# A change to a kernel

A Trainium2 kernel in Tile for eight cores. Each change is traced through the code before it is run; then its result is given, and at the end why.

## The inputs

From the reference program:

~~~python
kernel_name = 'mk_sandwich_d1_jaxref_r8_c62636'
~~~

The reference program's inputs, by name, type and shape, before any split over the cores:

~~~text
L0_attn_x: bfloat16 [16, 512, 128]
L0_attn_W_q: bfloat16 [128, 128]
L0_attn_b_q: bfloat16 [128]
L0_attn_W_k: bfloat16 [128, 128]
L0_attn_b_k: bfloat16 [128]
L0_attn_W_v: bfloat16 [128, 128]
L0_attn_b_v: bfloat16 [128]
L0_attn_W_o: bfloat16 [128, 128]
L0_attn_b_o: bfloat16 [128]
L0_attn_rel_k_table: bfloat16 [5, 8]
L0_attn_rel_v_table: bfloat16 [5, 8]
L0_ffn_router_w: bfloat16 [8, 128]
L0_ffn_router_bias: bfloat16 [8]
L0_ffn_sw1: bfloat16 [128, 256]
L0_ffn_sw3: bfloat16 [128, 256]
L0_ffn_sw2: bfloat16 [256, 128]
L0_ffn_ew1: bfloat16 [8, 128, 128]
L0_ffn_ew2: bfloat16 [8, 128, 128]
~~~

## The kernel

This version passes the check below.

~~~python
import concourse.bass as bass
from concourse import mybir
FP32 = mybir.dt.float32
BF = mybir.dt.bfloat16
AF = mybir.ActivationFunctionType
ALU = mybir.AluOpType
AX = mybir.AxisListType
H = 16
NE = 8
SCALE = 8.0 ** -0.5
EPS = 1e-5
def input_shard_spec():
    return {"L0_attn_x": (("core_a", "core_b", "hbm"), None, None)}
def kernel(tc, ins, outs):
    nc = tc.nc
    out = outs[0]
    g = {k.replace("L0_attn_", "").replace("L0_ffn_", ""): v for k, v in ins.items()}
    from contextlib import ExitStack
    with ExitStack() as st:
        cpool = st.enter_context(tc.sbuf_pool(name="const", bufs=1))
        wk = st.enter_context(tc.sbuf_pool(name="work", bufs=2))
        ppool = st.enter_context(tc.sbuf_pool(name="probs", bufs=4))
        big = st.enter_context(tc.psum_pool(name="big", bufs=2))
        accp = st.enter_context(tc.psum_pool(name="accp", bufs=2))
        misc = st.enter_context(tc.psum_pool(name="misc", bufs=2))
        def C(shape, dt, name):
            return cpool.tile(shape, dt, name=name)
        xt = C([128, 8, 128], BF, "xt")
        xv = g["x"][:, :, :].rearrange("b (t p) d -> p b t d", p=128)
        for lo, n in ((0, 2), (2, 2), (4, 4)):
            nc.sync.dma_start(out=xt[:, lo:lo + n, :], in_=xv[:, lo // 4, lo % 4:lo % 4 + n, :])
        xt2 = C([128, 4, 2, 128], BF, "xt2")
        w = {}
        for n, q in (("W_q", nc.scalar), ("W_k", nc.scalar), ("W_v", nc.sync)):
            w[n] = C([128, 128], BF, n)
            q.dma_start(out=w[n][:], in_=g[n][:, :])
        rows = C([11, 128], BF, "rows")
        nc.sync.dma_start(out=rows[8:9, :], in_=g["b_q"][:].unsqueeze(0))
        nc.sync.dma_start(out=rows[9:10, :], in_=g["b_k"][:].unsqueeze(0))
        nc.scalar.dma_start(out=rows[10:11, :], in_=g["b_v"][:].unsqueeze(0))
        nc.scalar.dma_start(out=rows[0:8, :], in_=g["router_w"][:, :])
        tabs = C([10, 8], BF, "tabs")
        nc.sync.dma_start(out=tabs[0:5, :], in_=g["rel_k_table"][:, :])
        nc.sync.dma_start(out=tabs[5:10, :], in_=g["rel_v_table"][:, :])
        bv_rep = C([128, 128], BF, "bv_rep")
        nc.scalar.dma_start(out=bv_rep[:], in_=g["b_v"][:].partition_broadcast(128))
        rv0_rep = C([128, 8], BF, "rv0_rep")
        nc.scalar.dma_start(out=rv0_rep[:], in_=g["rel_v_table"][0, :].partition_broadcast(128))
        w["W_o"] = C([128, 128], BF, "W_o")
        nc.sync.dma_start(out=w["W_o"][:], in_=g["W_o"][:, :])
        bo_rep = C([128, 128], BF, "bo_rep")
        nc.sync.dma_start(out=bo_rep[:], in_=g["b_o"][:].partition_broadcast(128))
        rb_rep = C([128, NE], BF, "rb_rep")
        nc.sync.dma_start(out=rb_rep[:], in_=g["router_bias"][:].partition_broadcast(128))
        sw1 = C([128, 256], BF, "sw1")
        nc.sync.dma_start(out=sw1[:], in_=g["sw1"][:, :])
        sw3 = C([128, 256], BF, "sw3")
        nc.sync.dma_start(out=sw3[:], in_=g["sw3"][:, :])
        sw2 = C([128, 2, 128], BF, "sw2")
        nc.sync.dma_start(out=sw2[:], in_=g["sw2"][:, :].rearrange("(c p) d -> p c d", p=128))
        ew1 = C([128, NE, 128], BF, "ew1")
        nc.sync.dma_start(out=ew1[:], in_=g["ew1"][:, :, :].rearrange("e p h -> p e h"))
        ew2 = C([128, NE, 128], BF, "ew2")
        nc.sync.dma_start(out=ew2[:], in_=g["ew2"][:, :, :].rearrange("e p h -> p e h"))
        nc.sync.dma_start(out=xt2[:], in_=g["x"][:, :, :].rearrange("b (u p i) d -> p (b u) i d", u=2, p=128, i=2))
        ident = C([128, 128], BF, "ident")
        nc.gpsimd.memset(ident[:], 0.0)
        nc.gpsimd.affine_select(out=ident[:], in_=ident[:], pattern=[[-1, 128]], compare_op=ALU.not_equal,
                                fill=1.0, base=0, channel_multiplier=1)
        identf = C([128, 128], FP32, "identf")
        nc.gpsimd.tensor_copy(out=identf[:], in_=ident[:])
        neghalf = C([128, 8], FP32, "neghalf")
        nc.gpsimd.memset(neghalf[:], -0.5)
        hm = C([128, H], FP32, "hm")
        nc.gpsimd.memset(hm[:], 1.0)
        nc.gpsimd.affine_select(out=hm[:], in_=hm[:], pattern=[[-8, H]], compare_op=ALU.is_ge,
                                fill=0.0, base=0, channel_multiplier=1)
        nc.gpsimd.affine_select(out=hm[:], in_=hm[:], pattern=[[8, H]], compare_op=ALU.is_ge,
                                fill=0.0, base=7, channel_multiplier=-1)
        bones = C([128, H, 8], BF, "bones")
        nc.gpsimd.tensor_copy(out=bones[:], in_=hm[:].unsqueeze(2).to_broadcast([128, H, 8]))
        pnum = C([128, H, 9], BF, "pnum")
        nc.gpsimd.memset(pnum[:], 0.0)
        nc.gpsimd.affine_select(out=pnum[:, :, 0:8], in_=pnum[:, :, 0:8], pattern=[[-8, H], [-1, 8]],
                                compare_op=ALU.not_equal, fill=1.0, base=0, channel_multiplier=1)
        pden = C([128, H, 9], BF, "pden")
        nc.gpsimd.memset(pden[:], 0.0)
        nc.gpsimd.tensor_scalar(out=pden[:, :, 8], in0=hm[:], scalar1=0.125, scalar2=0.0, op0=ALU.mult, op1=ALU.add)
        vaug = C([128, 8, H, 9], BF, "vaug")
        nc.gpsimd.memset(vaug[:, :, :, 8:9], 1.0)
        sel = C([128, NE, 128], BF, "sel")
        nc.gpsimd.memset(sel[:], 0.0)
        nc.gpsimd.affine_select(out=sel[:], in_=sel[:], pattern=[[-1, NE], [0, 128]], compare_op=ALU.not_equal,
                                fill=1.0, base=0, channel_multiplier=1)
        ones = C([128, 128], BF, "ones")
        nc.gpsimd.memset(ones[:], 1.0)
        comb = []
        for i in range(2):
            c = C([128, 2, 128], BF, f"comb{i}")
            nc.gpsimd.memset(c[:], 0.0)
            comb.append(c)
        bos = C([128, 128], BF, "bos")
        nc.gpsimd.tensor_scalar(out=bos[:], in0=bo_rep[:], scalar1=1.0 / 128, scalar2=0.0, op0=ALU.mult, op1=ALU.add)
        sw2h = C([128, 2, 128], BF, "sw2h")
        nc.gpsimd.tensor_scalar(out=sw2h[:], in0=sw2[:], scalar1=0.5, scalar2=0.0, op0=ALU.mult, op1=ALU.add)
        vb = C([128, H, 8], FP32, "vb")
        nc.gpsimd.tensor_tensor(out=vb[:], in0=bv_rep[:].rearrange("p (h d) -> p h d", d=8),
                                in1=rv0_rep[:].unsqueeze(1).to_broadcast([128, H, 8]), op=ALU.add)
        rb = C([128, NE], FP32, "rb")
        nc.gpsimd.tensor_copy(out=rb[:], in_=rb_rep[:])
        tabx = C([10, H, 8], BF, "tabx")
        nc.vector.tensor_copy(out=tabx[:], in_=tabs[:].unsqueeze(1).to_broadcast([10, H, 8]))
        ps_c = misc.tile([128, 32], FP32, name="ps_c", tag="m")
        nc.tensor.matmul(ps_c[:, 0:11], lhsT=rows[0:11, :], rhs=ident[0:11, 0:11], start=True, stop=True)
        nc.tensor.matmul(ps_c[:, 16:26], lhsT=tabx[:].rearrange("p h d -> p (h d)"),
                         rhs=ident[0:10, 0:10], start=True, stop=True)
        cols = C([128, 32], FP32, "cols")
        nc.vector.tensor_copy(out=cols[:, 0:11], in_=ps_c[:, 0:11])
        nc.vector.tensor_copy(out=cols[:, 16:26], in_=ps_c[:, 16:26])
        rwT = C([128, NE], FP32, "rwT")
        nc.vector.tensor_copy(out=rwT[:], in_=cols[:, 0:8])
        kb3 = C([128, 3], FP32, "kb3")
        nc.vector.tensor_scalar(out=kb3[:], in0=cols[:, 16:19], scalar1=cols[:, 9:10], scalar2=None, op0=ALU.add)
        vb3 = C([128, 3], FP32, "vb3")
        nc.vector.tensor_scalar(out=vb3[:], in0=cols[:, 21:24], scalar1=cols[:, 10:11], scalar2=None, op0=ALU.add)
        kd = C([128, 3], FP32, "kd")
        nc.vector.tensor_scalar(out=kd[:], in0=cols[:, 16:19], scalar1=cols[:, 16:17], scalar2=None, op0=ALU.subtract)
        def rstd_of(mv, n, name):
            ve = wk.tile([128, n], FP32, name=name + "_ve")
            nc.vector.tensor_scalar(out=ve[:], in0=mv[:, :, 1], scalar1=EPS, scalar2=None, op0=ALU.add)
            r = wk.tile([128, n], FP32, name=name + "_r")
            nc.gpsimd.tensor_tensor(out=r[:], in0=ve[:], in1=neghalf[:, 0:n], op=ALU.pow)
            return r
        def ln_stats(srcs, name):
            n = len(srcs)
            stt = wk.tile([128, n, 6], FP32, name=name + "_st")
            mv = wk.tile([128, n, 2], FP32, name=name + "_mv")
            for i, s in enumerate(srcs):
                nc.vector.bn_stats(out=stt[:, i, :], in_=s)
            for i in range(n):
                nc.vector.bn_aggr(out=mv[:, i, :], in_=stt[:, i, :])
            return mv, rstd_of(mv, n, name)
        xnT = C([128, 2, 512], BF, "xnT")
        QT = C([128, 2, 512], BF, "QT")
        K0 = C([128, 2, 512], BF, "K0")
        kpad = [C([128, H, 512], BF, f"kpad{b}") for b in range(2)]
        nc.gpsimd.memset(kpad[1][:], 0.0)
        numT = C([128, 2, 512], BF, "numT")
        denT = C([128, 2, 512], BF, "denT")
        def head(b, t0, nt):
            n, lo = 128 * nt, 128 * t0
            mv, r = ln_stats([xt[:, 4 * b + t0 + i, :] for i in range(nt)], "ln1")
            xn = wk.tile([128, nt, 128], BF, name="xn")
            for i in range(nt):
                nc.vector.tensor_scalar(out=xn[:, i, :], in0=xt[:, 4 * b + t0 + i, :], scalar1=mv[:, i, 0:1],
                                        scalar2=r[:, i:i + 1], op0=ALU.subtract, op1=ALU.mult)
            pt = misc.tile([128, nt, 128], BF, name="pt", tag="m")
            for i in range(nt):
                nc.tensor.transpose(pt[:, i, :], xn[:, i, :], ident[:])
            nc.vector.tensor_copy(out=xnT[:, b, lo:lo + n], in_=pt[:].rearrange("p a c -> p (a c)"))
            pk = misc.tile([128, n], FP32, name="pk", tag="m")
            nc.tensor.matmul(pk[:], lhsT=w["W_k"][:], rhs=xnT[:, b, lo:lo + n], start=True, stop=True)
            pq = misc.tile([128, n], FP32, name="pq", tag="m")
            nc.tensor.matmul(pq[:], lhsT=w["W_q"][:], rhs=xnT[:, b, lo:lo + n], start=True, stop=True)
            nc.scalar.activation(out=K0[:, b, lo:lo + n], in_=pk[:], func=AF.Identity, bias=kb3[:, 0:1])
            if b == 0:
                nc.vector.tensor_scalar(out=QT[:, b, lo:lo + n], in0=pq[:], scalar1=cols[:, 8:9],
                                        scalar2=None, op0=ALU.add)
            else:
                nc.scalar.activation(out=QT[:, b, lo:lo + n], in_=pq[:], func=AF.Identity, bias=cols[:, 8:9])
            pv = misc.tile([128, n], FP32, name="pv", tag="m")
            for i in range(nt):
                nc.tensor.matmul(pv[:, 128 * i:128 * i + 128], lhsT=xnT[:, b, lo + 128 * i:lo + 128 * i + 128],
                                 rhs=w["W_v"][:], start=True, stop=True)
            for h in range(H):
                if b == 0:
                    nc.vector.tensor_scalar(out=kpad[b][:, h, lo:lo + n], in0=K0[:, b, lo:lo + n],
                                            scalar1=hm[:, h:h + 1], scalar2=None, op0=ALU.mult)
                else:
                    nc.sync.dma_start(out=kpad[b][8 * h:8 * h + 8, h, lo:lo + n],
                                      in_=K0[8 * h:8 * h + 8, b, lo:lo + n])
                if h == 3:
                    nc.vector.tensor_tensor(out=vaug[:, 4 * b + t0:4 * b + t0 + nt, :, 0:8],
                                            in0=pv[:].rearrange("p (t h d) -> p t h d", t=nt, d=8),
                                            in1=vb[:].unsqueeze(1).to_broadcast([128, nt, H, 8]), op=ALU.add)
        def diag(b, lo, n):
            l1 = max(lo, 1)
            z = l1 - lo
            T = wk.tile([128, 2, n], BF, name="T")
            if z:
                nc.gpsimd.memset(T[:, 1, 0:1], 0.0)
            e = nc.vector
            e.scalar_tensor_tensor(out=T[:, 0, :], in0=K0[:, b, lo:lo + n], scalar=kd[:, 2:3],
                                   in1=QT[:, b, lo:lo + n], op0=ALU.add, op1=ALU.mult)
            e.scalar_tensor_tensor(out=T[:, 1, z:n], in0=K0[:, b, l1 - 1:lo + n - 1], scalar=kd[:, 1:2],
                                   in1=QT[:, b, l1:lo + n], op0=ALU.add, op1=ALU.mult)
            pc = big.tile([128, 2, n], FP32, name="pc", tag="S")
            for j in range(2):
                nc.tensor.matmul(pc[:, j, :], lhsT=bones[:].rearrange("p h d -> p (h d)"), rhs=T[:, j, :],
                                 start=True, stop=True)
            E = wk.tile([128, 2, n], BF, name="E")
            nc.scalar.activation(out=E[:], in_=pc[:], func=AF.Exp, scale=SCALE)
            if z:
                nc.gpsimd.memset(E[:, 1, 0:1], 0.0)
            pv = big.tile([128, 2, n], FP32, name="pvd", tag="S")
            nc.tensor.matmul(pv[:, 0, :], lhsT=w["W_v"][:], rhs=xnT[:, b, lo:lo + n], start=True, stop=True)
            nc.tensor.matmul(pv[:, 1, z:n], lhsT=w["W_v"][:], rhs=xnT[:, b, l1 - 1:lo + n - 1], start=True, stop=True)
            t1 = wk.tile([128, n], BF, name="t1")
            if z:
                nc.gpsimd.memset(t1[:, 0:1], 0.0)
            nc.vector.scalar_tensor_tensor(out=t1[:, z:n], in0=pv[:, 1, z:n], scalar=vb3[:, 1:2], in1=E[:, 1, z:n],
                                           op0=ALU.add, op1=ALU.mult)
            nu = numT[:, b, lo:lo + n]
            nc.vector.scalar_tensor_tensor(out=nu, in0=pv[:, 0, :], scalar=vb3[:, 2:3], in1=E[:, 0, :],
                                           op0=ALU.add, op1=ALU.mult)
            nc.vector.tensor_tensor(out=nu, in0=nu, in1=t1[:], op=ALU.add)
            nc.vector.tensor_tensor(out=denT[:, b, lo:lo + n], in0=E[:, 0, :], in1=E[:, 1, :], op=ALU.add)
        def attn_steps(b, u):
            if u == 1:
                halves = []
                for gp in range(2):
                    steps = []
                    for hg in (2 * gp, 2 * gp + 1):
                        for kb in (0, 1, 2):
                            steps.append([(4 * hg + i, kb, 256, 256) for i in range(4)])
                    steps.append([(8 * gp + i, 3, 384, 128) for i in range(8)])
                    halves.append(steps)
            else:
                halves = []
                for gp in range(2):
                    steps = []
                    for hg in (2 * gp, 2 * gp + 1):
                        steps.append([(4 * hg + i, 0, 0, 256) for i in range(4)])
                    steps.append([(8 * gp + i, 1, 128, 128) for i in range(8)])
                    halves.append(steps)
            return halves
        def acc_tile():
            return accp.tile([128, 2, H, 9], FP32, name="acc")
        def attn(b, u, acc, steps, first):
            last_exp = None
            for si, step in enumerate(steps):
                wd = step[0][3]
                S = big.tile([128, 1024], FP32, name="S", tag="S")
                for i, (h, kb, q0, wdt) in enumerate(step):
                    nc.tensor.matmul(S[:, i * wd:(i + 1) * wd], lhsT=kpad[b][:, h, 128 * kb:128 * kb + 128],
                                     rhs=QT[:, b, q0:q0 + wd], start=True, stop=True)
                P = ppool.tile([128, 1024], BF, name="P")
                last_exp = nc.scalar.activation(out=P[:], in_=S[:], func=AF.Exp, scale=SCALE)
                kb, q0 = step[0][1], step[0][2]
                rel = q0 - 128 * kb
                Pv = P[:].rearrange("p (n w) -> p n w", w=wd)
                n = len(step)
                if rel == 0:
                    cw = min(wd, 130)
                    nc.gpsimd.affine_select(out=Pv[:, :, 0:cw], in_=Pv[:, :, 0:cw], pattern=[[0, n], [1, cw]],
                                            compare_op=ALU.is_ge, fill=0.0, base=-2, channel_multiplier=-1)
                elif rel == 128:
                    nc.gpsimd.affine_select(out=Pv[:, :, 0:2], in_=Pv[:, :, 0:2], pattern=[[0, n], [1, 2]],
                                            compare_op=ALU.is_ge, fill=0.0, base=126, channel_multiplier=-1)
                for i, (h, kb, q0, wdt) in enumerate(step):
                    for o in range(0, wd, 128):
                        qt = (q0 + o) // 128 - 2 * u
                        nc.tensor.matmul(acc[:, qt, h, :], lhsT=P[:, i * wd + o:i * wd + o + 128],
                                         rhs=vaug[:, 4 * b + kb, h, :], start=first, stop=False,
                                         skip_group_check=True)
                        first = False
            return last_exp
        def finish_acc(b, u, acc):
            for qt in range(2):
                q = 256 * u + 128 * qt
                nc.tensor.matmul(acc[:, qt, :, :], lhsT=numT[:, b, q:q + 128], rhs=pnum[:], start=False,
                                 stop=False, skip_group_check=True)
                nc.tensor.matmul(acc[:, qt, :, :], lhsT=denT[:, b, q:q + 128], rhs=pden[:], start=False,
                                 stop=(qt == 1), skip_group_check=True)
            rc = wk.tile([128, 2, H], FP32, name="rc")
            nc.vector.reciprocal(out=rc[:], in_=acc[:, :, :, 8])
            O = wk.tile([128, 2, H, 8], BF, name="O")
            nc.vector.tensor_tensor(out=O[:], in0=acc[:, :, :, 0:8],
                                    in1=rc[:].unsqueeze(3).to_broadcast([128, 2, H, 8]), op=ALU.mult)
            return O
        def transpose2(src, name, dt=BF, idt=None):
            pt = misc.tile([128, 2, 128], dt, name="pt2", tag="m")
            for i in range(2):
                nc.tensor.transpose(pt[:, i, :], src[:, i, :], (idt or ident)[:])
            return pt
        def evac2(pt, name, dt=BF, eng=None):
            d = wk.tile([128, 256], dt, name=name)
            (eng or nc.vector).tensor_copy(out=d[:], in_=pt[:].rearrange("p a c -> p (a c)"))
            return d
        def post(b, u, O):
            OT = evac2(transpose2(O[:].rearrange("p a h d -> p a (h d)"), "OT"), "OT")
            pa = misc.tile([128, 2, 128], FP32, name="pa", tag="m")
            for i in range(2):
                nc.tensor.matmul(pa[:, i, :], lhsT=OT[:, i::2], rhs=w["W_o"][:], start=True, stop=False)
                nc.tensor.matmul(pa[:, i, :], lhsT=ones[:], rhs=bos[:], start=False, stop=True)
            mv, r = ln_stats([pa[:, i, :] for i in range(2)], "lna")
            x1 = wk.tile([128, 2, 128], FP32, name="x1", bufs=4)
            for i in range(2):
                nc.vector.scalar_tensor_tensor(out=x1[:, i, :], in0=pa[:, i, :], scalar=r[:, i:i + 1],
                                               in1=xt2[:, 2 * b + u, i, :], op0=ALU.mult, op1=ALU.add)
            mr = wk.tile([128, 2], FP32, name="mr", bufs=4)
            nc.gpsimd.tensor_tensor(out=mr[:], in0=mv[:, :, 0], in1=r[:], op=ALU.mult)
            mv2, r2 = ln_stats([x1[:, i, :] for i in range(2)], "lnb")
            xf = wk.tile([128, 2, 128], FP32, name="xf")
            for i in range(2):
                nc.vector.tensor_scalar(out=xf[:, i, :], in0=x1[:, i, :], scalar1=mv2[:, i, 0:1],
                                        scalar2=r2[:, i:i + 1], op0=ALU.subtract, op1=ALU.mult)
            pt = transpose2(xf, "xfT", FP32, identf)
            xfT = evac2(pt, "xfT", FP32)
            xhT = wk.tile([128, 256], BF, name="xhT", bufs=4)
            nc.vector.tensor_copy(out=xhT[:], in_=xfT[:])
            pl = misc.tile([128, 2, NE], FP32, name="pl", tag="m")
            for i in range(2):
                nc.tensor.matmul(pl[:, i, :], lhsT=xfT[:, 128 * i:128 * i + 128], rhs=rwT[:], start=True, stop=True)
            s = wk.tile([128, 2, NE], FP32, name="s")
            nc.scalar.activation(out=s[:], in_=pl[:], func=AF.Tanh, scale=0.5)
            nc.vector.tensor_scalar(out=s[:], in0=s[:], scalar1=0.5, scalar2=0.5, op0=ALU.mult, op1=ALU.add)
            ss = wk.tile([128, 2, NE], FP32, name="ss")
            nc.vector.tensor_tensor(out=ss[:], in0=s[:], in1=rb[:].unsqueeze(1).to_broadcast([128, 2, NE]), op=ALU.add)
            m8 = wk.tile([128, 2, 8], FP32, name="m8")
            for i in range(2):
                nc.vector.max(out=m8[:, i, :], in_=ss[:, i, :])
            nc.vector.tensor_tensor(out=ss[:], in0=ss[:], in1=m8[:, :, 1:2].to_broadcast([128, 2, NE]), op=ALU.is_ge)
            nc.vector.tensor_tensor(out=s[:], in0=s[:], in1=ss[:], op=ALU.mult)
            den = wk.tile([128, 2], FP32, name="den")
            nc.vector.tensor_reduce(out=den[:], in_=s[:], axis=AX.X, op=ALU.add)
            alt = wk.tile([128, 2], FP32, name="alt")
            nc.gpsimd.tensor_scalar(out=alt[:], in0=den[:], scalar1=1e-9, scalar2=0.5, op0=ALU.is_le, op1=ALU.mult)
            de = wk.tile([128, 2], FP32, name="de")
            nc.vector.tensor_scalar(out=de[:], in0=den[:], scalar1=1e-9, scalar2=None, op0=ALU.add)
            nc.vector.reciprocal(out=de[:], in_=de[:])
            nc.vector.scalar_tensor_tensor(out=de[:], in0=den[:], scalar=1e-9, in1=de[:], op0=ALU.is_gt, op1=ALU.mult)
            cb = comb[u]
            nc.gpsimd.tensor_tensor(out=ss[:], in0=ss[:], in1=alt[:].unsqueeze(2).to_broadcast([128, 2, NE]), op=ALU.mult)
            for i in range(2):
                nc.vector.scalar_tensor_tensor(out=cb[:, i, 0:NE], in0=s[:, i, :], scalar=de[:, i:i + 1],
                                               in1=ss[:, i, :], op0=ALU.mult, op1=ALU.add)
            cT = wk.tile([128, 256], BF, name="cT", bufs=4)
            nc.vector.tensor_copy(out=cT[:], in_=transpose2(cb, "cT")[:].rearrange("p a c -> p (a c)"))
            p1 = big.tile([128, 2, 2, 256], FP32, name="p1", tag="S")
            for c in range(2):
                nc.tensor.matmul(p1[:, 0, c, :], lhsT=sw1[:, 128 * c:128 * c + 128], rhs=xhT[:], start=True, stop=True)
            for c in range(2):
                nc.tensor.matmul(p1[:, 1, c, :], lhsT=sw3[:, 128 * c:128 * c + 128], rhs=xhT[:], start=True, stop=True)
            th = wk.tile([128, 512], BF, name="th")
            h1 = p1[:, 0, :, :].rearrange("p c t -> p (c t)")
            h3 = p1[:, 1, :, :].rearrange("p c t -> p (c t)")
            nc.scalar.activation(out=th[:], in_=h1, func=AF.Tanh, scale=0.5)
            uu = wk.tile([128, 512], BF, name="uu")
            nc.vector.scalar_tensor_tensor(out=uu[:], in0=th[:], scalar=1.0, in1=h1, op0=ALU.add, op1=ALU.mult)
            gs = wk.tile([128, 2, 256], BF, name="gs", bufs=4)
            nc.vector.tensor_tensor(out=gs[:].rearrange("p c t -> p (c t)"), in0=uu[:], in1=h3, op=ALU.mult)
            return b, u, x1, mr, xhT, cT, gs
        def ffn(b, u, x1, mr, xhT, cT, gs):
            G = wk.tile([128, NE, 256], BF, name="G")
            gl = None
            for half in range(2):
                pe = big.tile([128, 4, 256], FP32, name="pe", tag="S")
                for e in range(4):
                    nc.tensor.matmul(pe[:, e, :], lhsT=ew1[:, 4 * half + e, :], rhs=xhT[:], start=True, stop=True)
                hh = wk.tile([128, 4, 256], BF, name="hh")
                gl = nc.scalar.activation(out=hh[:], in_=pe[:], func=AF.Gelu)
                pcb = big.tile([128, 4, 256], FP32, name="pcb", tag="S")
                for e in range(4):
                    nc.tensor.matmul(pcb[:, e, :], lhsT=sel[:, 4 * half + e, :], rhs=cT[:], start=True, stop=True)
                nc.vector.tensor_tensor(out=G[:, 4 * half:4 * half + 4, :], in0=hh[:], in1=pcb[:], op=ALU.mult)
            py = misc.tile([128, 2, 128], FP32, name="py", tag="m")
            for i in range(2):
                for c in range(2):
                    nc.tensor.matmul(py[:, i, :], lhsT=gs[:, c, 128 * i:128 * i + 128], rhs=sw2h[:, c, :],
                                     start=(c == 0), stop=False)
                for e in range(NE):
                    nc.tensor.matmul(py[:, i, :], lhsT=G[:, e, 128 * i:128 * i + 128], rhs=ew2[:, e, :],
                                     start=False, stop=(e == NE - 1))
            mv, r = ln_stats([py[:, i, :] for i in range(2)], "lnc")
            k = wk.tile([128, 2], FP32, name="k")
            nc.vector.tensor_tensor(out=k[:], in0=mv[:, :, 0], in1=r[:], op=ALU.mult)
            nc.vector.tensor_tensor(out=k[:], in0=k[:], in1=mr[:], op=ALU.add)
            yy = wk.tile([128, 2, 128], FP32, name="yy")
            res = wk.tile([128, 2, 128], BF, name="res", bufs=4)
            for i in range(2):
                nc.vector.scalar_tensor_tensor(out=yy[:, i, :], in0=py[:, i, :], scalar=r[:, i:i + 1],
                                               in1=x1[:, i, :], op0=ALU.mult, op1=ALU.add)
                nc.vector.tensor_scalar(out=res[:, i, :], in0=yy[:, i, :], scalar1=k[:, i:i + 1], scalar2=None,
                                        op0=ALU.subtract)
            return res, gl
        ov = out[:, :, :].rearrange("(r b) (u p i) d -> b u p r (i d)", r=8, u=2, p=128, i=2)
        def ship(b, u, res):
            every = cpool.tile([128, 8, 256], BF, name=f"every{b}{u}")
            with tc.collective(replica_groups=[list(range(8))], shared_outs=[every[:]], sems=1) as cc:
                (recv,) = cc.sems
                cc.remote_dma_broadcast_einops(every[:], res[:].rearrange("p t d -> p (t d)"), remote_sem=recv,
                                               repeat="R p f -> S p R f")
                cc.wait_inc(recv, 16, acquire=[every[:]])
            nc.sync.dma_start(out=ov[b, u], in_=every[:])
        head(0, 0, 2)
        a00 = acc_tile()
        for hs in attn_steps(0, 0):
            attn(0, 0, a00, hs, hs is not None and hs[0][0][0] == 0)
        diag(0, 0, 256)
        o00 = finish_acc(0, 0, a00)
        head(0, 2, 2)
        a01 = acc_tile()
        h0, h1 = attn_steps(0, 1)
        attn(0, 1, a01, h0, True)
        diag(0, 256, 256)
        head(1, 0, 4)
        attn(0, 1, a01, h1, False)
        o01 = finish_acc(0, 1, a01)
        f00 = post(0, 0, o00)
        diag(1, 0, 512)
        a10 = acc_tile()
        for n, hs in enumerate(attn_steps(1, 0)):
            attn(1, 0, a10, hs, n == 0)
        o10 = finish_acc(1, 0, a10)
        f01 = post(0, 1, o01)
        a11 = acc_tile()
        h0, h1 = attn_steps(1, 1)
        le = attn(1, 1, a11, h0, True)
        f10 = post(1, 0, o10)
        with tc.issue_after(le.ins):
            r00, _ = ffn(*f00)
            r01, _ = ffn(*f01)
            r10, gl = ffn(*f10)
        with tc.issue_after(gl.ins):
            attn(1, 1, a11, h1, False)
        o11 = finish_acc(1, 1, a11)
        ship(0, 0, r00)
        ship(0, 1, r01)
        ship(1, 0, r10)
        f11 = post(1, 1, o11)
        r11, _ = ffn(*f11)
        ship(1, 1, r11)
~~~

## The check

Each version is built for the chip and then run in the instruction-level simulator with its race detector on. The run must end, and the outputs must be finite and agree with the reference within bounds. A version can fail by a data race, a semaphore race, a deadlock, NaN or inf, wrong values, a read of memory that it has not written, or a refusal by the build. The simulator fills memory that was never written with NaN and refuses most reads of bytes that still belong to an earlier tile. Tile gives a tile its slot at its first write; tiles of one tag take their slots in the order in which the code first writes them, while other ready work may be reordered; a deadlock over slots is found when the kernel is built.

## Change 1, to the kernel above

~~~diff
--- before.py
+++ after.py
@@ -27,48 +27,31 @@
             return cpool.tile(shape, dt, name=name)
         xt = C([128, 8, 128], BF, "xt")
         xv = g["x"][:, :, :].rearrange("b (t p) d -> p b t d", p=128)
-        for lo, n in ((0, 2), (2, 2), (4, 4)):
+        w = {n: C([128, 128], BF, n) for n in ("W_q", "W_k", "W_v", "W_o")}
+        rows = C([11, 128], BF, "rows")
+        tabs = C([10, 8], BF, "tabs")
+        bv_rep = C([128, 128], BF, "bv_rep")
+        rv0_rep = C([128, 8], BF, "rv0_rep")
+        def load_x(lo, n):
             nc.sync.dma_start(out=xt[:, lo:lo + n, :], in_=xv[:, lo // 4, lo % 4:lo % 4 + n, :])
-        xt2 = C([128, 4, 2, 128], BF, "xt2")
-        w = {}
-        for n, q in (("W_q", nc.scalar), ("W_k", nc.scalar), ("W_v", nc.sync)):
-            w[n] = C([128, 128], BF, n)
-            q.dma_start(out=w[n][:], in_=g[n][:, :])
-        rows = C([11, 128], BF, "rows")
-        nc.sync.dma_start(out=rows[8:9, :], in_=g["b_q"][:].unsqueeze(0))
-        nc.sync.dma_start(out=rows[9:10, :], in_=g["b_k"][:].unsqueeze(0))
-        nc.scalar.dma_start(out=rows[10:11, :], in_=g["b_v"][:].unsqueeze(0))
-        nc.scalar.dma_start(out=rows[0:8, :], in_=g["router_w"][:, :])
-        tabs = C([10, 8], BF, "tabs")
+        load_x(0, 2)
+        nc.scalar.dma_start(out=w["W_k"][:], in_=g["W_k"][:, :])
         nc.sync.dma_start(out=tabs[0:5, :], in_=g["rel_k_table"][:, :])
+        nc.scalar.dma_start(out=rows[9:10, :], in_=g["b_k"][:].unsqueeze(0))
         nc.sync.dma_start(out=tabs[5:10, :], in_=g["rel_v_table"][:, :])
-        bv_rep = C([128, 128], BF, "bv_rep")
+        nc.scalar.dma_start(out=rows[8:9, :], in_=g["b_q"][:].unsqueeze(0))
+        nc.sync.dma_start(out=rows[10:11, :], in_=g["b_v"][:].unsqueeze(0))
+        nc.scalar.dma_start(out=w["W_q"][:], in_=g["W_q"][:, :])
+        nc.sync.dma_start(out=rows[0:8, :], in_=g["router_w"][:, :])
+        nc.scalar.dma_start(out=w["W_v"][:], in_=g["W_v"][:, :])
+        load_x(2, 2)
         nc.scalar.dma_start(out=bv_rep[:], in_=g["b_v"][:].partition_broadcast(128))
-        rv0_rep = C([128, 8], BF, "rv0_rep")
         nc.scalar.dma_start(out=rv0_rep[:], in_=g["rel_v_table"][0, :].partition_broadcast(128))
-        w["W_o"] = C([128, 128], BF, "W_o")
-        nc.sync.dma_start(out=w["W_o"][:], in_=g["W_o"][:, :])
-        bo_rep = C([128, 128], BF, "bo_rep")
-        nc.sync.dma_start(out=bo_rep[:], in_=g["b_o"][:].partition_broadcast(128))
-        rb_rep = C([128, NE], BF, "rb_rep")
-        nc.sync.dma_start(out=rb_rep[:], in_=g["router_bias"][:].partition_broadcast(128))
-        sw1 = C([128, 256], BF, "sw1")
-        nc.sync.dma_start(out=sw1[:], in_=g["sw1"][:, :])
-        sw3 = C([128, 256], BF, "sw3")
-        nc.sync.dma_start(out=sw3[:], in_=g["sw3"][:, :])
-        sw2 = C([128, 2, 128], BF, "sw2")
-        nc.sync.dma_start(out=sw2[:], in_=g["sw2"][:, :].rearrange("(c p) d -> p c d", p=128))
-        ew1 = C([128, NE, 128], BF, "ew1")
-        nc.sync.dma_start(out=ew1[:], in_=g["ew1"][:, :, :].rearrange("e p h -> p e h"))
-        ew2 = C([128, NE, 128], BF, "ew2")
-        nc.sync.dma_start(out=ew2[:], in_=g["ew2"][:, :, :].rearrange("e p h -> p e h"))
-        nc.sync.dma_start(out=xt2[:], in_=g["x"][:, :, :].rearrange("b (u p i) d -> p (b u) i d", u=2, p=128, i=2))
+        load_x(4, 4)
         ident = C([128, 128], BF, "ident")
         nc.gpsimd.memset(ident[:], 0.0)
         nc.gpsimd.affine_select(out=ident[:], in_=ident[:], pattern=[[-1, 128]], compare_op=ALU.not_equal,
                                 fill=1.0, base=0, channel_multiplier=1)
-        identf = C([128, 128], FP32, "identf")
-        nc.gpsimd.tensor_copy(out=identf[:], in_=ident[:])
         neghalf = C([128, 8], FP32, "neghalf")
         nc.gpsimd.memset(neghalf[:], -0.5)
         hm = C([128, H], FP32, "hm")
@@ -77,59 +60,78 @@
                                 fill=0.0, base=0, channel_multiplier=1)
         nc.gpsimd.affine_select(out=hm[:], in_=hm[:], pattern=[[8, H]], compare_op=ALU.is_ge,
                                 fill=0.0, base=7, channel_multiplier=-1)
-        bones = C([128, H, 8], BF, "bones")
-        nc.gpsimd.tensor_copy(out=bones[:], in_=hm[:].unsqueeze(2).to_broadcast([128, H, 8]))
-        pnum = C([128, H, 9], BF, "pnum")
-        nc.gpsimd.memset(pnum[:], 0.0)
-        nc.gpsimd.affine_select(out=pnum[:, :, 0:8], in_=pnum[:, :, 0:8], pattern=[[-8, H], [-1, 8]],
-                                compare_op=ALU.not_equal, fill=1.0, base=0, channel_multiplier=1)
-        pden = C([128, H, 9], BF, "pden")
-        nc.gpsimd.memset(pden[:], 0.0)
-        nc.gpsimd.tensor_scalar(out=pden[:, :, 8], in0=hm[:], scalar1=0.125, scalar2=0.0, op0=ALU.mult, op1=ALU.add)
         vaug = C([128, 8, H, 9], BF, "vaug")
-        nc.gpsimd.memset(vaug[:, :, :, 8:9], 1.0)
-        sel = C([128, NE, 128], BF, "sel")
-        nc.gpsimd.memset(sel[:], 0.0)
-        nc.gpsimd.affine_select(out=sel[:], in_=sel[:], pattern=[[-1, NE], [0, 128]], compare_op=ALU.not_equal,
-                                fill=1.0, base=0, channel_multiplier=1)
-        ones = C([128, 128], BF, "ones")
-        nc.gpsimd.memset(ones[:], 1.0)
-        comb = []
-        for i in range(2):
-            c = C([128, 2, 128], BF, f"comb{i}")
-            nc.gpsimd.memset(c[:], 0.0)
-            comb.append(c)
-        bos = C([128, 128], BF, "bos")
-        nc.gpsimd.tensor_scalar(out=bos[:], in0=bo_rep[:], scalar1=1.0 / 128, scalar2=0.0, op0=ALU.mult, op1=ALU.add)
-        sw2h = C([128, 2, 128], BF, "sw2h")
-        nc.gpsimd.tensor_scalar(out=sw2h[:], in0=sw2[:], scalar1=0.5, scalar2=0.0, op0=ALU.mult, op1=ALU.add)
-        vb = C([128, H, 8], FP32, "vb")
-        nc.gpsimd.tensor_tensor(out=vb[:], in0=bv_rep[:].rearrange("p (h d) -> p h d", d=8),
-                                in1=rv0_rep[:].unsqueeze(1).to_broadcast([128, H, 8]), op=ALU.add)
-        rb = C([128, NE], FP32, "rb")
-        nc.gpsimd.tensor_copy(out=rb[:], in_=rb_rep[:])
         tabx = C([10, H, 8], BF, "tabx")
         nc.vector.tensor_copy(out=tabx[:], in_=tabs[:].unsqueeze(1).to_broadcast([10, H, 8]))
         ps_c = misc.tile([128, 32], FP32, name="ps_c", tag="m")
-        nc.tensor.matmul(ps_c[:, 0:11], lhsT=rows[0:11, :], rhs=ident[0:11, 0:11], start=True, stop=True)
         nc.tensor.matmul(ps_c[:, 16:26], lhsT=tabx[:].rearrange("p h d -> p (h d)"),
                          rhs=ident[0:10, 0:10], start=True, stop=True)
+        nc.tensor.matmul(ps_c[:, 0:11], lhsT=rows[0:11, :], rhs=ident[0:11, 0:11], start=True, stop=True)
         cols = C([128, 32], FP32, "cols")
+        nc.vector.tensor_copy(out=cols[:, 16:26], in_=ps_c[:, 16:26])
         nc.vector.tensor_copy(out=cols[:, 0:11], in_=ps_c[:, 0:11])
-        nc.vector.tensor_copy(out=cols[:, 16:26], in_=ps_c[:, 16:26])
-        rwT = C([128, NE], FP32, "rwT")
-        nc.vector.tensor_copy(out=rwT[:], in_=cols[:, 0:8])
         kb3 = C([128, 3], FP32, "kb3")
         nc.vector.tensor_scalar(out=kb3[:], in0=cols[:, 16:19], scalar1=cols[:, 9:10], scalar2=None, op0=ALU.add)
-        vb3 = C([128, 3], FP32, "vb3")
-        nc.vector.tensor_scalar(out=vb3[:], in0=cols[:, 21:24], scalar1=cols[:, 10:11], scalar2=None, op0=ALU.add)
-        kd = C([128, 3], FP32, "kd")
-        nc.vector.tensor_scalar(out=kd[:], in0=cols[:, 16:19], scalar1=cols[:, 16:17], scalar2=None, op0=ALU.subtract)
+        rwT, vb3, kd = cols[:, 0:8], C([128, 3], FP32, "vb3"), C([128, 3], FP32, "kd")
+        vb = C([128, H, 8], FP32, "vb")
+        def late_constants():
+            nc.gpsimd.memset(vaug[:, :, :, 8:9], 1.0)
+            nc.gpsimd.tensor_tensor(out=vb[:], in0=bv_rep[:].rearrange("p (h d) -> p h d", d=8),
+                                    in1=rv0_rep[:].unsqueeze(1).to_broadcast([128, H, 8]), op=ALU.add)
+        sw1 = C([128, 256], BF, "sw1")
+        sw3 = C([128, 256], BF, "sw3")
+        sw2 = C([128, 2, 128], BF, "sw2")
+        ew1 = C([128, NE, 128], BF, "ew1")
+        ew2 = C([128, NE, 128], BF, "ew2")
+        xt2 = C([128, 4, 2, 128], BF, "xt2")
+        bo_rep = C([128, 128], BF, "bo_rep")
+        rb_rep = C([128, NE], BF, "rb_rep")
+        bones = C([128, H, 8], BF, "bones")
+        pnum = C([128, H, 9], BF, "pnum")
+        pden = C([128, H, 9], BF, "pden")
+        identf = C([128, 128], FP32, "identf")
+        sel = C([128, NE, 128], BF, "sel")
+        ones = C([128, 128], BF, "ones")
+        comb = [C([128, 2, 128], BF, f"comb{i}") for i in range(2)]
+        bos = C([128, 128], BF, "bos")
+        sw2h = C([128, 2, 128], BF, "sw2h")
+        rb = C([128, NE], FP32, "rb")
+        dmy = C([128, 1], FP32, "dmy")
+        def later_constants():
+            nc.vector.tensor_scalar(out=vb3[:], in0=cols[:, 21:24], scalar1=cols[:, 10:11], scalar2=None, op0=ALU.add)
+            nc.vector.tensor_scalar(out=kd[:], in0=cols[:, 16:19], scalar1=cols[:, 16:17], scalar2=None,
+                                    op0=ALU.subtract)
+            nc.gpsimd.tensor_copy(out=bones[:], in_=hm[:].unsqueeze(2).to_broadcast([128, H, 8]))
+            nc.gpsimd.memset(pnum[:], 0.0)
+            nc.gpsimd.affine_select(out=pnum[:, :, 0:8], in_=pnum[:, :, 0:8], pattern=[[-8, H], [-1, 8]],
+                                    compare_op=ALU.not_equal, fill=1.0, base=0, channel_multiplier=1)
+            nc.gpsimd.memset(pden[:], 0.0)
+            nc.gpsimd.tensor_scalar(out=pden[:, :, 8], in0=hm[:], scalar1=0.125, scalar2=0.0, op0=ALU.mult, op1=ALU.add)
+            nc.sync.dma_start(out=w["W_o"][:], in_=g["W_o"][:, :])
+            nc.sync.dma_start(out=bo_rep[:], in_=g["b_o"][:].partition_broadcast(128))
+            nc.sync.dma_start(out=xt2[:], in_=g["x"][:, :, :].rearrange("b (u p i) d -> p (b u) i d", u=2, p=128, i=2))
+            nc.sync.dma_start(out=rb_rep[:], in_=g["router_bias"][:].partition_broadcast(128))
+            nc.sync.dma_start(out=sw1[:], in_=g["sw1"][:, :])
+            nc.sync.dma_start(out=sw3[:], in_=g["sw3"][:, :])
+            nc.sync.dma_start(out=sw2[:], in_=g["sw2"][:, :].rearrange("(c p) d -> p c d", p=128))
+            nc.sync.dma_start(out=ew1[:], in_=g["ew1"][:, :, :].rearrange("e p h -> p e h"))
+            nc.sync.dma_start(out=ew2[:], in_=g["ew2"][:, :, :].rearrange("e p h -> p e h"))
+        def last_constants():
+            nc.gpsimd.memset(ones[:], 1.0)
+            nc.gpsimd.tensor_copy(out=identf[:], in_=ident[:])
+            nc.gpsimd.memset(dmy[:], 0.0)
+            for c in comb:
+                nc.gpsimd.memset(c[:], 0.0)
+            nc.gpsimd.tensor_scalar(out=bos[:], in0=bo_rep[:], scalar1=1.0 / 128, scalar2=0.0, op0=ALU.mult, op1=ALU.add)
+            nc.gpsimd.tensor_copy(out=rb[:], in_=rb_rep[:])
+            nc.gpsimd.memset(sel[:], 0.0)
+            nc.gpsimd.affine_select(out=sel[:], in_=sel[:], pattern=[[-1, NE], [0, 128]], compare_op=ALU.not_equal,
+                                    fill=1.0, base=0, channel_multiplier=1)
+            nc.gpsimd.tensor_scalar(out=sw2h[:], in0=sw2[:], scalar1=0.5, scalar2=0.0, op0=ALU.mult, op1=ALU.add)
         def rstd_of(mv, n, name):
-            ve = wk.tile([128, n], FP32, name=name + "_ve")
-            nc.vector.tensor_scalar(out=ve[:], in0=mv[:, :, 1], scalar1=EPS, scalar2=None, op0=ALU.add)
             r = wk.tile([128, n], FP32, name=name + "_r")
-            nc.gpsimd.tensor_tensor(out=r[:], in0=ve[:], in1=neghalf[:, 0:n], op=ALU.pow)
+            nc.vector.tensor_scalar(out=mv[:, :, 1], in0=mv[:, :, 1], scalar1=EPS, scalar2=None, op0=ALU.add)
+            nc.gpsimd.tensor_tensor(out=r[:], in0=mv[:, :, 1], in1=neghalf[:, 0:n], op=ALU.pow)
             return r
         def ln_stats(srcs, name):
             n = len(srcs)
@@ -144,7 +146,6 @@
         QT = C([128, 2, 512], BF, "QT")
         K0 = C([128, 2, 512], BF, "K0")
         kpad = [C([128, H, 512], BF, f"kpad{b}") for b in range(2)]
-        nc.gpsimd.memset(kpad[1][:], 0.0)
         numT = C([128, 2, 512], BF, "numT")
         denT = C([128, 2, 512], BF, "denT")
         def head(b, t0, nt):
@@ -220,10 +221,10 @@
                 halves = []
                 for gp in range(2):
                     steps = []
+                    steps.append([(8 * gp + i, 3, 384, 128) for i in range(8)])
                     for hg in (2 * gp, 2 * gp + 1):
-                        for kb in (0, 1, 2):
+                        for kb in (2, 1, 0):
                             steps.append([(4 * hg + i, kb, 256, 256) for i in range(4)])
-                    steps.append([(8 * gp + i, 3, 384, 128) for i in range(8)])
                     halves.append(steps)
             else:
                 halves = []
@@ -393,19 +394,26 @@
                                                repeat="R p f -> S p R f")
                 cc.wait_inc(recv, 16, acquire=[every[:]])
             nc.sync.dma_start(out=ov[b, u], in_=every[:])
-        head(0, 0, 2)
+        late_constants()
+        with tc.high_priority():
+            head(0, 0, 2)
         a00 = acc_tile()
-        for hs in attn_steps(0, 0):
-            attn(0, 0, a00, hs, hs is not None and hs[0][0][0] == 0)
+        s00 = attn_steps(0, 0)
+        attn(0, 0, a00, s00[0], True)
+        later_constants()
+        head(0, 2, 2)
+        attn(0, 0, a00, s00[1], False)
         diag(0, 0, 256)
         o00 = finish_acc(0, 0, a00)
-        head(0, 2, 2)
         a01 = acc_tile()
-        h0, h1 = attn_steps(0, 1)
-        attn(0, 1, a01, h0, True)
+        s01 = attn_steps(0, 1)
+        attn(0, 1, a01, s01[0], True)
+        for h in range(0, H, 4):
+            nc.gpsimd.memset(kpad[1][:, h:h + 4, :], 0.0)
+        last_constants()
         diag(0, 256, 256)
         head(1, 0, 4)
-        attn(0, 1, a01, h1, False)
+        attn(0, 1, a01, s01[1], False)
         o01 = finish_acc(0, 1, a01)
         f00 = post(0, 0, o00)
         diag(1, 0, 512)
@@ -415,19 +423,16 @@
         o10 = finish_acc(1, 0, a10)
         f01 = post(0, 1, o01)
         a11 = acc_tile()
-        h0, h1 = attn_steps(1, 1)
-        le = attn(1, 1, a11, h0, True)
+        s11 = attn_steps(1, 1)
+        attn(1, 1, a11, s11[0], True)
         f10 = post(1, 0, o10)
+        le = attn(1, 1, a11, s11[1], False)
         with tc.issue_after(le.ins):
-            r00, _ = ffn(*f00)
-            r01, _ = ffn(*f01)
-            r10, gl = ffn(*f10)
-        with tc.issue_after(gl.ins):
-            attn(1, 1, a11, h1, False)
+            nc.scalar.activation(out=dmy[:], in_=dmy[:], func=AF.Gelu)
         o11 = finish_acc(1, 1, a11)
-        ship(0, 0, r00)
-        ship(0, 1, r01)
-        ship(1, 0, r10)
         f11 = post(1, 1, o11)
-        r11, _ = ffn(*f11)
-        ship(1, 1, r11)
+        with tc.issue_after(le.ins):
+            fs = [f00, f01, f10, f11]
+            for f in fs:
+                r, _ = ffn(*f)
+                ship(f[0], f[1], r)
~~~

### Trace

1. The hunks, in order.
   - Loads: `w` becomes a dict of four tiles. `rows`, `tabs`, `bv_rep` and `rv0_rep` are declared first, their DMAs and the `xt` loads are reordered, and the `rows` DMAs are re-dealt between `nc.sync` and `nc.scalar`.
   - Constants: `ps_c` matmuls and `cols` copies swap order. `rwT` becomes `cols[:, 0:8]`. The rest moves into `late_constants`, `later_constants` and `last_constants`, and `dmy` [128,1] is new.
   - `rstd_of`: the `_ve` tile is gone and EPS is added into `mv[:, :, 1]` in place.
   - `kpad[1]` memset is removed from the top and becomes four memsets later.
   - `attn_steps`, u == 1: the kb=3 step comes first, then kb 2, 1, 0.
   - Main sequence: `high_priority` around the first head; `head(0,2,2)` sits between the halves of `attn(0,0)`; all of attention ends before any `ffn`; ships move inside the ffn loop and inside `issue_after(le.ins)`.

2. Loads. Are all bytes still written? `xt` is covered by `load_x(0,2)`, `(2,2)` and `(4,4)`; with `lo // 4`, `lo % 4` these are b=0 t 0-1, b=0 t 2-3, b=1 t 0-3. `rows` gets 0:8 router_w, 8 b_q, 9 b_k and 10 b_v. `tabs` gets 0:5 and 5:10. W_q, W_k and W_v load at the top and W_o in `later_constants`. Every destination has the same source as before. The queue changes need no ordering between DMAs: their destinations are disjoint, and Tile places the semaphores for their readers.

3. `ps_c`. Two single matmuls with start=True write columns 16:26 and then 0:11 of one bank. The second clears has_written bits over the bank but not the data, as the Trainium skill's PSUM page states, and neither group accumulates further. Both matmuls are traced before the copies. Columns 11-15 and 26-31 stay unwritten; the reads are 0:8, 8:9, 9:10, 10:11, 16:19 and 21:24, all within written ranges.

4. `rwT`. Can `rhs=rwT[:]` take it? It is now an access pattern, not a tile, and slicing one again is already done on `src[:, i, :]` in `transpose2`. It is fp32, 128 partitions by 8 contiguous columns, against fp32 `xfT`. Column j holds router_w row j transposed, exactly what the old copy took. `cols` has no write after the two copies.

5. Write before read for each moved constant.
   - `late_constants()` precedes `head(0,0,2)`: `vb` reads `bv_rep` and `rv0_rep`, both loaded. `vaug[..., 8:9]` is set before any attn, and head writes only 0:8.
   - `later_constants()` precedes `diag(0,0,256)` and the first `finish_acc`: vb3, kd, bones, pnum and pden are ready. pden's 0:8 is zeroed by its memset.
   - `last_constants()` precedes `post(0,0,o00)`: ones, identf, comb, bos, rb, sel and sw2h. Their inputs `bo_rep`, `rb_rep` and `sw2` were loaded in `later_constants`. sw1, sw3, ew1, ew2, W_o and xt2 are loaded there too.
   - hm, neghalf and ident remain at the top. `dmy` is zeroed before the Gelu that reads and writes it.
   This closes for every name.

6. `kpad[1]`. `for h in range(0, H, 4)` covers 0:4, 4:8, 8:12 and 12:16, all 512 columns. It is traced before `head(1,0,4)`, whose DMAs write 8-partition strips. The overlap makes a tracked write-after-write, so each strip waits for its memset. No reader of `kpad[1]` comes before `attn(1,0)`.

7. In-place EPS. Does a later reader of `mv` want the bare variance? The uses are `mv[:, i, 0:1]` in head, `mv[:, :, 0]` for `mr`, `mv2[:, i, 0:1]`, and `mv[:, :, 0]` for `k`. All are index 0, the mean. The pow on GpSimd reads SBUF operands only. The operation is elementwise with the same access pattern in and out, so the overlap warning for shifted operands does not apply.

8. Step reorder, a01, half 0. The first step is `(i, 3, 384, 128)` for 8 heads: S width 8*128=1024, rel=0, cw=128, mask j-p-2>=0. qt = 384//128 - 2 = 1. The first matmul, into acc[:,1,0,:], has start=True; it clears the bits of the bank. The acc tile is 2*16*9*4 = 1152 bytes, so one bank. Later matmuls use start=False: clear bits overwrite, set bits add. Next, kb=2 with q0=256 gives rel=0, wd=256, cw=130; acc[:,0,0] overwrites and acc[:,1,0] adds. kb=1 gives rel=128 and the two-column mask; kb=0 gives rel=256 and no mask. Half 1 starts with first=False and heads 8-15 have clear bits, so they overwrite. By the end both qt and all 16 heads are written, and `finish_acc` adds onto set bits. Only the summing order changes.

9. `attn(0,0)` split. `s00[0]` has True and `s00[1]` False, the values the old expression produced. `head(0,2,2)` between them writes columns 256:512 of K0, QT and kpad[0], while `s00[1]` reads keys and queries 0:256. `diag(0,256)` reads K0 column 255, written by the first head.

10. Slots. Tag "acc" has 2 slots: a10 needs a00's last read in `o00`, traced earlier; a11 needs a01's in `o01`, likewise. Tag "O" has 2: o10 needs `post(0,0)`, which comes before it; o11 needs `post(0,1)`, also earlier. Now four post results are held at once, because no ffn runs before `post(1,1)`. Is a fifth needed? x1, mr, xhT, cT and gs all have bufs=4 and there are exactly four posts, so no post waits for an ffn. `res` also has 4.

11. Tag "S", 2 slots. `post(1,0)`'s p1 is traced before `s11[1]`, and `post(1,1)`'s p1 before every `pe`. p1 is released after its tanh, uu and gs, whose slots are free. In ffn, `pe` is consumed by Gelu, `pcb` by the multiply. The order is consistent throughout. Tag "m": `ps_c` takes the first slot and pk in the high-priority head waits for a slot, freed by copies that depend only on loads and ident. No cycle. PSUM: 2*2 + 2 + 2 = 8 banks, unchanged.

12. `issue_after(le.ins)`. le is the last Exp of `s11[1]`. The dummy Gelu and the ffn Gelus get an order edge after it on ScalarE. Does le depend on any of them? Its S tile waits only for earlier S readers, and its P slot (bufs=4) for acc matmuls of `s11[1]`. None is in the block, so there is no cycle. Tanh of `post(1,1)` lies outside the block and free of edges. The old gl edge, which held `h1` after the ffns, is removed along with its need.

13. Ships inside the block. `ship(f[0], f[1], r)` takes b and u from the tuple's first two items, giving 00, 01, 10, 11 on every core. Could a core's wait block a peer? Each collective sends its own `res` before `wait_inc(recv, 16, ...)`, the sequence is the same on all eight cores, and ready signals are exempt from issue_after edges. Each `every{b}{u}` is its own tile, used once, so no receive lands on bytes still being stored. `res` with 4 slots is never reused during a send. Which semaphore each collective gets is not in the printed lines; the four collectives keep their order.

14. Space: `_ve` tiles go, the separate `rwT` tile goes, and 4 bytes of `dmy` per partition are added, so no growth that matters.

15. Forecast. Nothing found leads to a failure. The riskiest new access is the fourth live post result, closed by `bufs=4` on x1, mr, xhT, cT and gs with exactly four posts. Next is the kb=3 start, closed by the bank-wide bit clear on the first matmul. The residual risk is the ships within `issue_after` and the use of `high_priority`, whose workings are not printed. A pass is expected.

Verdict before the run: it passes the check (chance of passing: 87 in 100).

### Result

The version passed the check.

## Why change 1 passed

A near version read memory that it had not written, or went out of bounds:

~~~text
concourse.bass_interp.WorkerFailure: Worker process crashed during simulation: 1 (exit code 1), 2 (exit code 1), 3 (exit code 1), 4 (exit code 1), 5 (exit code 1), 6 (exit code 1), 7 (exit code 1), 8 (exit code 1)
Worker 1 raised RuntimeError: Attempt to read data for sbuf tensor vb_159 (id: 24) accessed memory that's uninitialized
(The other workers' errors are in this exception's `raised`, and on stderr.)
~~~

From that version to this one:

~~~diff
--- before.py
+++ after.py
@@ -395,6 +395,7 @@
                 cc.wait_inc(recv, 16, acquire=[every[:]])
             nc.sync.dma_start(out=ov[b, u], in_=every[:])
-        head(0, 0, 2)
         late_constants()
+        with tc.high_priority():
+            head(0, 0, 2)
         a00 = acc_tile()
         s00 = attn_steps(0, 0)
~~~

The easiest break was a constant moved into a function called too late. Tile orders a read only after writers already traced. In `head`, the `h == 3` branch reads `in1=vb[:]...`. The only writer of `vb` is the `nc.gpsimd.tensor_tensor(out=vb[:], ...)` now inside `late_constants()`.

The passing version traces `late_constants()` and then `head(0, 0, 2)`, so the VectorE add waits for that write. `with tc.high_priority():` may favour the head's instructions, but the passing run fits a priority that does not override the dependency.

The near version called `head(0, 0, 2)` first. Its read then had no earlier writer to wait for, and the simulator stopped on `vb_159`, "accessed memory that's uninitialized". That version also lacked `high_priority`, but the message names the tile and the reversed calls account for it. The rule comes from the Tile dependency hook and the message.

The same placement keeps the other groups right: `later_constants()` comes before `diag(0, 0, 256)`, and `last_constants()` before `post(0, 0, o00)`. The four-deep buffers hold four posts' results, and the kb=3 step goes first with `start=first`, clearing the bits of the 1152-byte accumulator's bank.

On a chip. No chip run of this version is shown, and a pass in the simulator leaves that open.

The trace in hindsight. The forecast was right. Step 5 decided it: "`late_constants()` precedes `head(0,0,2)`: `vb` reads `bv_rep` and `rv0_rep`, both loaded". That is the order the near version reversed. Step 15 ranked the fourth live post result as riskiest and left `vb` out, although step 5 had closed it.

Recounted: 1152 bytes for the accumulator, 8 PSUM banks, four posts against `bufs=4`, and four memsets covering 16 heads.

Step 13 asked whether a wait could block a peer; by default `cc.wait_inc` executes nothing and holds no engine. Its semaphore assignment rested on code that is not printed, as did the workings of `high_priority`; the pass shows only that neither led to a failure in the simulator.

To carry over. When constant setup moves into functions called later, check for each tile that the call writing it is traced before the first call reading it, since Tile orders a read only after writers it has already seen.
